# A change to a kernel

A Trainium2 kernel in raw Bass. Each change is traced through the code before it is run; then its result is given, and at the end why.

## The inputs

From the reference program:

~~~python
kernel_name = 'mk_early_fusion_embed_d1_tok_img768_r4_8785c7'
~~~

The reference program's inputs, by name, type and shape:

~~~text
x: float32 [64, 3, 224, 224]
x_txt: int32 [64, 77]
L0_tok_W: float32 [192, 768]
L0_tok_b: float32 [192]
L0_tok_class_token: float32 [192]
L0_tok_pos_emb: float32 [197, 192]
L0_txt_emb: float32 [8000, 192]
L0_txt_Wq: float32 [64, 192]
L0_txt_bq: float32 [192]
L0_txt_Wk: float32 [64, 192]
L0_txt_bk: float32 [192]
L0_txt_Wv: float32 [64, 192]
L0_txt_bv: float32 [192]
L0_txt_Wf: float32 [192, 192]
L0_txt_bf: float32 [192]
L0_txt_g1: float32 [192]
L0_txt_b1: float32 [192]
L0_txt_g2: float32 [192]
L0_txt_b2: float32 [192]
L0_attn_Wq: float32 [192, 256]
L0_attn_Wk: float32 [192, 256]
L0_attn_Wv: float32 [192, 256]
L0_attn_Wo: float32 [256, 192]
L0_attn_Wg: float32 [192, 192]
L0_ffn_ln_w: float32 [192]
L0_ffn_w_router: float32 [192, 16]
L0_ffn_wi: float32 [16, 192, 768]
L0_ffn_wo: float32 [16, 768, 192]
~~~

## The kernel

This version passes the check below. Parts that the changes do not touch are left out, as marked.

~~~python
from contextlib import ExitStack
import numpy as np
import concourse.bass as bass
from concourse import mybir
F32 = mybir.dt.float32
I32 = mybir.dt.int32
BF16 = mybir.dt.bfloat16
ALU = mybir.AluOpType
ACT = mybir.ActivationFunctionType
AX = mybir.AxisListType
ds = bass.ds
BATCH = 64
TXT = 77
IMG = 196
SEQ = 1 + IMG + TXT
D = 192
# ... lines 17 to 25 left out
GATHERS = 4
# ... lines 27 to 29 left out
LN_EPS = 1e-5
C_OFF = (0, 99, 197)
C_LEN = (99, 98, 77)
CH = 99
NC_ = 3
PADT = C_OFF[2] + CH
KD = D // 96
AH, AD = 4, 64
DIM = AH * AD
AT0, AT1, AT2 = 0, SEQ, SEQ + (SEQ - C_OFF[1])
ATW = AT2 + C_LEN[2]
EXP = 16
CAP = 64
REGION = BATCH * CAP
TILE = 128
TILES = -(-BATCH * SEQ // TILE) + EXP
TABLE = EXP * REGION + TILE
NO_ROW = 1 << 20
ROW = 2 * D + 4
# ... lines 49 to 52 left out
        self.engine, self.sem, self.base, self.n = engine, sem, 0, 0
    def step(self, instruction):
        instruction.then_inc(self.sem, 1)
        self.n += 1
    def settle(self):
        self.engine.wait_ge(self.sem, self.base + self.n)
    def enter(self, offset):
        self.outer, self.base, self.n = (self.base + self.n, self.base + self.n + offset, 0)
# ... lines 61 to 63 left out
        self.base, self.n = self.start + per_turn * turns, 0
# ... lines 65 to 73 left out
def text_phase(nc, io, txt, ident, sems):
    with ExitStack() as ctx:
        S = Scope(nc, ctx, "t")
        S.sem = lambda name: sems.sem(f"t_{name}")
# ... lines 78 to 83 left out
        rows = S.sb("rows", [TXT, 2, GATHERS, D])
# ... lines 85 to 110 left out
        ps_qk = S.ps("qk", [128, 512])
# ... lines 112 to 121 left out
        staged, projected, k_made = S.sem("staged"), S.sem("projected"), S.sem("k_made")
# ... lines 123 to 125 left out
        scored, topped, exp_done, normed = S.sem("scored"), S.sem("topped"), S.sem("exp_done"), S.sem("normed")
# ... lines 127 to 130 left out
        dve_chain, passed_dve, passed_pool = S.sem("dve_chain"), S.sem("passed_dve"), S.sem("passed_pool")
# ... lines 132 to 149 left out
        def _(sp):
# ... lines 151 to 167 left out
            def turn(n, b, pair, quad, p4):
                if p4 % 2 == 0 and within(b, 2):
                    spread(pair + 1, (p4 // 2 + 1) % 2)
# ... lines 171 to 174 left out
        def _(pool):
# ... lines 176 to 178 left out
            with pool.Fori(0, BATCH // (2 * GATHERS)) as j:
                for par in range(2):
# ... lines 181 to 185 left out
                    for g in range(GATHERS):
                        pool.indirect_dma_start(
                            out=rows[:, par, g, :], out_offset=None, in_=io["emb"],
                            in_offset=bass.IndirectOffsetOnAxis(ap=ids_now[:, par, g:g + 1], axis=0),
# ... lines 190 to 197 left out
            def turn(n, b, pair, quad, p4):
                if p4 % 2 and within(b, 4):
                    pool.wait_ge(v_projected, n + 1)
                    pool.wait_ge(normed, 4 * n)
                    carry(pool, passed_pool)
                    stage(pair + 2, b + 3, p4 // 2)
                for r in range(4):
                    pool.wait_ge(inverted, 4 * n + r + 1)
                    pool.tensor_tensor(probs[0:TXT, p4 % 2, r, :, :], probs[0:TXT, p4 % 2, r, :, :],
                                       rinv[:, p4 % 2, r, :].unsqueeze(2).to_broadcast([TXT, 3, TXT]),
                                       ALU.mult).then_inc(normed, 1)
# ... lines 209 to 221 left out
        def _(act):
            act.wait_ge(loaded, 16 * LOADS)
            def turn(n, b, pair, quad, p4):
                par = p4 % 2
                for r in range(4):
                    if r == 2 and within(b, 2):
                        if par:
                            k_relu(pair + 1, (p4 // 2 + 1) % 2)
                        else:
                            act.wait_ge(q_in[p4 // 2], 64 * quad + 64)
                            q_relu(pair + 1)
                    act.wait_ge(topped, 4 * n + r + 1)
                    for c in range(3):
                        e = act.activation(probs[0:TXT, par, r, c, :], ps_s[0:TXT, r, c * TXT:(c + 1) * TXT], ACT.Exp,
                                           bias=top[:, r, c:c + 1], accum_out=rsum[:, par, r, c:c + 1])
                    e.then_inc(exp_done, 1)
# ... lines 238 to 273 left out
        def _(pe):
# ... lines 275 to 297 left out
            def turn_probs(n, p4):
                for r in range(4):
                    pe.wait_ge(normed, 4 * n + r + 1)
                    for c in range(3):
                        hh = 3 * (r % 2) + c
# ... lines 303 to 316 left out
            def turn(n, b, pair, quad, p4):
                pe.wait_ge(q_in[p4 // 2], 64 * quad + 64)
                pe.wait_ge(k_made, pair + 1)
                for r in range(3):
                    pe.wait_ge(exp_done, 4 * n + r + 1)
                    scores(n, p4, r)
                pe.wait_ge(exp_done, 4 * n + 4)
                pe.wait_ge(v_read, n + 1)
                if within(b, 1):
                    project_v(((p4 + 1) // 2) % 2, (p4 + 1) % 2)
                scores(n, p4, 3)
                if within(b, 2):
                    if p4 % 2:
                        pe.wait_ge(q_made, pair + 2)
                    project(pair + 1, (p4 // 2 + 1) % 2, p4 % 2)
                if p4 or not isinstance(b, int) or b:
                    turn_probs(n - 1, (p4 + 3) % 4)
                if p4 or not isinstance(b, int) or b:
                    mix(n - 1, (p4 + 3) % 4)
            with pe.Fori(0, LAYERS) as layer:
# ... lines 337 to 344 left out
                with pe.Fori(0, FSTEPS // 2) as j:
                    for par in range(2):
                        pe.wait_ge(t_ready, layer * FSTEPS + 2 * j + par + 1)
                        lo, hi = tb[:, par, 0, :], tb[0:D1, par, 1, :]
# ... lines 349 to 358 left out
        def _(dve):
# ... lines 360 to 393 left out
            def turn(n, b, pair, quad, p4):
                for r in range(4):
                    dve.wait_ge(scored, 4 * n + r + 1)
                    if r == 2 and not (isinstance(b, int) and b < 2):
                        add_mixed(n - 2, b - 2)
                    if r == 3 and within(b, 1):
                        v_relu(n + 1, (p4 + 1) % 4)
                    dve.tensor_reduce(out=top[:, r, :], in_=ps_s[0:TXT, r, 0:3 * TXT].rearrange("p (c t) -> p c t", c=3),
                                      axis=AX.X, op=ALU.max, negate=True).then_inc(topped, 1)
                if p4 or not isinstance(b, int) or b:
                    copy_probs(n - 1)
                invert(n, p4 % 2, 0)
                invert(n, p4 % 2, 2)
# ... lines 407 to 422 left out
            def affine(aff, count, which, n, ready):
# ... lines 424 to 426 left out
                dve.tensor_scalar(var_eps[:], mv[:, :, 1], BN_EPS, None, ALU.add).then_inc(var_ready, 1)
# ... lines 428 to 432 left out
                dve.tensor_tensor(aff[:, 1, :], vecs[:, which + 1, :], shift[:], ALU.subtract).then_inc(ready, 1)
            LAYER_CHAIN = FSTEPS + 6
            with dve.Fori(0, LAYERS) as layer:
                ch.enter(layer * LAYER_CHAIN)
                start, base = ch.start, ch.base
                n0 = layer * BATCH
                dve.wait_ge(aff2_ready, layer + 1)
                dve.tensor_scalar(h[0:D1, 1, :], h[0:D1, 1, :], aff2[0:D1, 0, 1:2], aff2[0:D1, 1, 1:2],
                                  ALU.mult, ALU.add).then_inc(base_high, 1)
# ... lines 442 to 447 left out
                dve.sem_inc(passed_dve, 1)
                affine(aff1, BATCH, 1, 2 * layer + 1, aff1_ready)
                done = ch.n
                with dve.Fori(0, FSTEPS // 2) as j:
                    for par in range(2):
# ... lines 453 to 461 left out
                        dve.bn_stats(out=stats[0:D1, 1, ds(q, 1), :], in_=h[0:D1, 1, ds(q * FCOL, FCOL)]).then_inc(u_ready, 1)
                ch.base, ch.n = base, done + FSTEPS
                dve.wait_ge(u_ready, (layer + 1) * FSTEPS + 2)
                dve.sem_inc(passed_dve, 1)
# ... lines 466 to 468 left out
            with dve.Fori(0, BATCH // 2) as j:
                for par in range(2):
                    b = 2 * j + par
                    dve.wait_ge(y_turned, b + 1)
                    dve.tensor_copy(txt[:, ds(b, 1), :], ps_s[0:TXT, par, 0:D]).then_inc(y_stored, 1)
def carry(engine, sem):
    engine.sem_inc(sem, 1)
def fusion_phase(nc, io, out, txt, ident, rows_dram, table_dram, run, sems):
    with ExitStack() as ctx:
        S = Scope(nc, ctx, "f")
        S.sem = lambda name: sems.sem(f"f_{name}")
        xk = S.sb("patches", [128, 2, KP, 2 * CH])
        wt = S.sb("w_tok", [128, KP, D])
        posb = S.sb("pos_bias", [CH, 2, D])
# ... lines 483 to 489 left out
        lnw = S.sb("lnw", [CH, D])
        mask = S.sb("mask", [CH, ATW])
        tri = S.sb("tri", [CH, CH], BF16)
        ones = S.sb("ones", [CH, CH], BF16)
        rank = S.sb("rank", [CH, NC_, EXP])
        minus_half = S.sb("minus_half", [CH, NC_])
        pad_ids = S.sb("pad_ids", [128, TABLE // 128], I32)
        tid = S.sb("tid", [CH, NC_])
        tid_i = S.sb("tid_i", [CH, 2, NC_], I32)
        h = S.sb("h", [CH, 4, NC_, D])
        st1, st2 = S.sb("st1", [CH, NC_, 6]), S.sb("st2", [CH, NC_, 6])
        mv1, mv2 = S.sb("mv1", [CH, NC_, 2]), S.sb("mv2", [CH, NC_, 2])
        ve1, ve2 = S.sb("ve1", [CH, NC_]), S.sb("ve2", [CH, NC_])
        rs1, rs2, rms = S.sb("rs1", [CH, NC_]), S.sb("rs2", [CH, NC_]), S.sb("rms", [CH, NC_])
# ... lines 504 to 506 left out
        e_sb = S.sb("e", [128, 4, SEQ])
        r_sb = S.sb("r", [128, 4, SEQ])
        qk = S.sb("qk", [128, 2, 4, PADT])
        va = S.sb("va", [128, 2, NC_, AH, AD + 1])
        th = S.sb("th", [CH, 2, NC_, D])
        at = S.sb("at", [128, AH, ATW])
# ... lines 513 to 516 left out
        ln2 = S.sb("ln2", [CH, NC_, D])
        rt = S.sb("rt", [CH, 2, NC_, ROW])
        nT = S.sb("nT", [128, KD, PADT])
        best = S.sb("best", [CH, NC_])
        eq, less, ex = (S.sb(n, [CH, NC_, EXP]) for n in ("eq", "less", "ex"))
        esum = S.sb("esum", [CH, NC_])
        ranked = S.sb("ranked", [CH, NC_, EXP])
        first = S.sb("first", [CH, NC_])
        hot = S.sb("hot", [CH, NC_, EXP], BF16)
        at_cum, at_run = S.sb("at_cum", [CH, NC_, EXP]), S.sb("at_run", [CH, NC_, EXP])
        prio, place, over = (S.sb(n, [CH, NC_]) for n in ("prio", "place", "over"))
        slot0 = S.sb("slot0", [CH, NC_])
        slot = S.sb("slot", [CH, 2, NC_], I32)
        ob = S.sb("ob", [CH, 2, NC_, D])
        B = [S.ps(f"bank{n}", [128, 512]) for n in range(8)]
        loaded, made, filled = S.sem("loaded"), S.sem("made"), S.sem("filled")
        xk_in = [S.sem("xk_in0"), S.sem("xk_in1")]
        rows_out = [S.sem("rows_out0"), S.sem("rows_out1")]
        slots_out = [S.sem("slots_out0"), S.sem("slots_out1")]
        (tok_done, h_ready, text_ready, var1, rstd1, ln1, xT_turned, xT_lo, xT_hi, qk_done, qk_read, fm,
         vg_done, vg_ready, at_done, masked, num_done, o_ready, oT_turned, oT_ready, oT_high, y_done, h2_ready,
         var2, rstd2, rms_ready, l_ready, normed, base_ready, nT_turned, nT_ready, lg_done, ex_in, ex_ready,
         rp_ready, hot_ready, cum_done, slots_ready, ob_ready, pool_chain, chain, passed_dve, passed_pool) = (S.sem(n) for n in (
             "tok_done", "h_ready", "text_ready", "var1", "rstd1", "ln1", "xT_turned", "xT_lo", "xT_hi", "qk_done",
             "qk_read", "fm", "vg_done", "vg_ready", "at_done", "masked", "num_done", "o_ready", "oT_turned", "oT_ready", "oT_high",
             "y_done", "h2_ready", "var2", "rstd2", "rms_ready", "l_ready", "normed", "base_ready", "nT_turned",
             "nT_ready", "lg_done", "ex_in", "ex_ready", "rp_ready", "hot_ready", "cum_done", "slots_ready", "ob_ready",
             "pool_chain", "chain", "passed_dve", "passed_pool"))
# ... lines 545 to 557 stand in the diff
        @block.sync
        def _(sp):
            sp.dma_start(wt[:], io["w_tok"]).then_inc(loaded, 16)
            sp.dma_start(posb[:], io["pos_emb"]).then_inc(loaded, 16)
            sp.dma_start(bias[:], io["tok_bias"]).then_inc(loaded, 16)
            for t, n in ((wq, "a_wq"), (wk, "a_wk"), (wv, "a_wv"), (wg, "a_wg")):
# ... lines 564 to 566 left out
            sp.dma_start(lnw[:], io["ln_w"].partition_broadcast(CH)).then_inc(loaded, 16)
            sp.dma_start(mask[:], io["mask"]).then_inc(loaded, 16)
            sp.dma_start(rank[:], io["rank"]).then_inc(loaded, 16)
            sp.wait_ge(made, MADE)
            sp.dma_start(table_dram.rearrange("(p n) o -> p (n o)", p=128), pad_ids[:]).then_inc(filled, 16)
            def load_patches(b, p2):
                sp.wait_ge(tok_done, b + 1)
                carry(sp, passed_sp)
                sp.dma_start(xk[:, p2, :, :].rearrange("p k t -> p (k t)"),
                             io["patches"][ds(b, 1), :, :].rearrange("b p n -> (b p) n")).then_inc(xk_in[p2], 16)
            def store_rows(b, q):
                sp.wait_ge(ob_ready, b + 1)
                carry(sp, passed_sp)
                for n in range(NC_):
                    rows = slice(0, C_LEN[n])
                    sp.dma_start(rows_v[ds(b, 1), C_OFF[n]:C_OFF[n] + C_LEN[n], :].rearrange("b t n -> (b t) n"),
                                 rt[rows, q, n, :]).then_inc(rows_out[q], 16)
                    sp.dma_start(out[ds(b, 1), C_OFF[n]:C_OFF[n] + C_LEN[n], :].rearrange("b t n -> (b t) n"),
                                 ob[rows, q, n, :]).then_inc(rows_out[q], 16)
# ... lines 586 to 596 left out
            for q in range(2):
                sp.wait_ge(rows_out[q], 16 * 6 * (BATCH // 2))
        @block.gpsimd
        def _(pool):
            pool.memset(pad_ids[:], NO_ROW).then_inc(made, 1)
# ... lines 602 to 604 left out
                pool.memset(t[:], 0.0).then_inc(made, 1)
            pool.memset(va[:], 1.0).then_inc(made, 1)
            pool.memset(minus_half[:], -0.5).then_inc(made, 1)
            pool.memset(ones[:], 1.0).then_inc(made, 1)
            pool.iota(tid[:], [[CH, NC_]], base=0, channel_multiplier=1, allow_small_or_imprecise_dtypes=True).then_inc(made, 1)
            pool.wait_ge(made, MADE)
# ... lines 611 to 617 stand in the diff
                        pool.wait_ge(l_ready, i - 3)
                    pool.tensor_copy(h[0:TXT, p4, 2, :], txt[:, ds(i, 1), :].rearrange("p b n -> p (b n)")).then_inc(text_ready, 1)
                if c:
                    pool.wait_ge(var2, i - 2)
                    pool.tensor_tensor(rs2[:], ve2[:], minus_half[:], ALU.pow).then_inc(rstd2, 1)
                    pool.wait_ge(rstd2, i - 2)
                    ch.step(pool.tensor_tensor(ms1[:], mv2[:, :, 1], rs2[:], ALU.mult))
                    ch.settle()
                    ch.step(pool.tensor_tensor(ms2[:], ms1[:], rs2[:], ALU.mult))
                    ch.settle()
                    carry(pool, passed_pool)
                    ch.step(pool.tensor_scalar(ms3[:], ms2[:], 1e-6, None, ALU.add))
                    ch.settle()
                    pool.tensor_tensor(rms[:], ms3[:], minus_half[:], ALU.pow).then_inc(rms_ready, 1)
                if a:
                    pool.wait_ge(var1, i + 1)
                    pool.tensor_tensor(rs1[:], ve1[:], minus_half[:], ALU.pow).then_inc(rstd1, 1)
                if c:
                    q = 1 - p2
                    pool.wait_ge(normed, i - 2)
                    pool.tensor_tensor(rt[:, q, :, D:2 * D], h[:, (p4 + 1) % 4, :, :], ln2[:], ALU.add).then_inc(base_ready, 1)
                    pool.wait_ge(rp_ready, i - 2)
                    carry(pool, passed_pool)
                    for n in range(NC_):
                        mm = pool.tensor_scalar(ob[:, q, n, :], rt[:, q, n, 0:D], rt[:, q, n, 2 * D:2 * D + 1], None, ALU.mult)
# ... lines 643 to 649 stand in the diff
                        pool.indirect_dma_start(
                            out=table_dram, out_offset=bass.IndirectOffsetOnAxis(ap=slot[rows, q, n:n + 1], axis=0),
# ... lines 652 to 674 stand in the diff
                    for n in range(4):
                        act.wait_ge(qk_done, 4 * (i - 1) + n + 1)
                        act.wait_ge(fm, 4 * (i - 1) + n + 1)
                        act.activation(e_sb[:, n, :], B[3 + n][:, 0:SEQ], ACT.Exp)
                        act.activation(r_sb[:, n, :], B[3 + n][:, 0:SEQ], ACT.Relu).then_inc(qk_read, 1)
                if c:
                    act.wait_ge(nT_turned, i - 2)
                    act.activation(nT[0:96, 0, 0:SEQ], B[1][0:96, 0:SEQ], ACT.Copy)
                    act.activation(nT[0:96, 1, 0:SEQ], B[2][0:96, 0:SEQ], ACT.Copy).then_inc(nT_ready, 1)
                if b1:
                    act.wait_ge(vg_done, 4 * (i - 1) + 1)
                    act.activation(va[0:CH, q, 0:2, :, 0:AD], B[3][0:CH, :].rearrange("p (c h e) -> p c h e", c=2, h=AH), ACT.Copy)
                    act.wait_ge(vg_done, 4 * (i - 1) + 2)
                    act.activation(va[0:CH, q, 2, :, 0:AD], B[4][0:CH, 0:DIM].rearrange("p (h e) -> p h e", h=AH), ACT.Copy)
                    act.wait_ge(vg_done, 4 * (i - 1) + 3)
# ... lines 690 to 704 stand in the diff
            pe.wait_ge(loaded, 16 * LOADS)
            pe.wait_ge(made, MADE)
            pe.sem_inc(tok_done, 2)
            def tokens(i, p2):
                pe.wait_ge(h_ready, i + 1)
                pe.wait_ge(xk_in[p2], 16 * ((i - p2) // 2) + 16 if isinstance(i, int) else 8 * (i - p2) + 16)
# ... lines 711 to 714 left out
                mm.then_inc(tok_done, 1)
# ... lines 716 to 721 left out
            def attend(m, p2, projected):
                pe.wait_ge(fm, 4 * m + 8)
                for g in range(2):
                    for part in range(2):
                        for r in range(2):
                            n = 4 * g + 2 * part + r
                            bank = B[3 + n % 4]
                            if n >= 4:
                                pe.wait_ge(masked, 8 * m + n - 3)
                            elif projected:
                                pe.wait_ge(qk_read, 4 * (m + 1) + n + 1)
                            kh = qk[AD * r:AD * r + AD, p2, 2 + g, :]
                            qh = qk[AD * r:AD * r + AD, p2, g, :]
                            if part == 0:
                                mm = pe.matmul(bank[0:CH, 0:SEQ], kh[:, 0:CH], qh[:, 0:SEQ], start=True, stop=True)
                            else:
                                w1 = SEQ - C_OFF[1]
                                pe.matmul(bank[0:CH, 0:w1], kh[:, C_OFF[1]:C_OFF[1] + CH], qh[:, C_OFF[1]:SEQ], start=True, stop=True)
                                mm = pe.matmul(bank[0:CH, w1:w1 + C_LEN[2]], kh[:, C_OFF[2]:PADT], qh[:, C_OFF[2]:SEQ],
                                               start=True, stop=True)
                            mm.then_inc(at_done, 1)
            def queries_keys(m, p2, attended, finished):
                pe.wait_ge(xT_lo, m + 1)
                pe.wait_ge(xT_hi, m + 1)
                if finished:
                    pe.wait_ge(h2_ready, m - 1)
# ... lines 748 to 754 left out
            def values_gate(m, p2, attended):
                for n, (w, width, chunks) in enumerate(((wv, DIM, (0, 1)), (wv, DIM, (2,)), (wg, D, (0, 1)), (wg, D, (2,)))):
                    if attended:
                        pe.wait_ge(masked, 8 * (m - 1) + n + 5)
                    else:
                        pe.wait_ge(qk_read, 4 * m + n + 1)
# ... lines 761 to 765 left out
            def numerators(m, p2, projected):
                pe.wait_ge(masked, 8 * m + 8)
                if projected:
                    pe.wait_ge(vg_ready, m + 2)
                for n in range(NC_):
                    for hh in range(AH):
                        for jj in range(n + 1):
                            at0 = (AT0, AT1, AT2)[jj] + C_OFF[n] - C_OFF[jj]
                            mm = pe.matmul(B[3 + n][0:C_LEN[n], hh * (AD + 1):(hh + 1) * (AD + 1)],
                                           at[:, hh, at0:at0 + C_LEN[n]], va[:, p2, jj, hh, :],
                                           start=(jj == 0), stop=(jj == n))
                    mm.then_inc(num_done, 1)
            def counts(m):
                pe.wait_ge(hot_ready, m + 1)
                for n in range(NC_):
                    for jj in range(n + 1):
                        w = tri if jj == n else ones
                        pe.matmul(B[7][0:CH, n * EXP:(n + 1) * EXP], w[0:C_LEN[jj], :], hot[0:C_LEN[jj], jj, :],
                                  start=(jj == 0), stop=(jj == n))
                for jj in range(NC_):
# ... lines 786 to 805 stand in the diff
                    for n in range(NC_):
                        for k in range(KD):
# ... lines 808 to 815 stand in the diff
                if b2:
                    pe.wait_ge(o_ready, i - 1)
                    if a:
                        pe.wait_ge(xT_lo, i + 1)
                        pe.wait_ge(xT_hi, i + 1)
                    for k in range(2):
                        for n in range(NC_):
                            mm = pe.transpose(B[1 + k][:, C_OFF[n]:C_OFF[n] + C_LEN[n]],
# ... lines 824 to 831 stand in the diff
                    for n in range(NC_):
                        bank, col = (B[6], n * D) if n < 2 else (B[3], 0)
                        for k in range(2):
# ... lines 835 to 840 stand in the diff
            ch = Chain(dve, chain)
            dve.sem_inc(h_ready, 1)
            dve.sem_inc(fm, 4)
            dve.sem_inc(slots_ready, 1)
            dve.wait_ge(loaded, 16 * LOADS)
            dve.wait_ge(made, MADE)
            ch.step(dve.tensor_tensor(posb[:], posb[:], bias[:], ALU.add))
            ch.step(dve.tensor_copy(tri[:], mask[:, 0:CH]))
            ch.step(dve.tensor_scalar(run[:], rank[:, 0, :], -float(REGION), float(REGION * EXP - 1), ALU.mult, ALU.add))
            ch.settle()
            ch.step(dve.tensor_scalar(tid[:, 2:3], tid[:, 2:3], float(C_OFF[2] - 2 * CH - 0), None, ALU.add))
# ... lines 852 to 861 stand in the diff
                        mm = dve.bn_stats(out=st2[:, n, :], in_=h[:, hc, n, :])
                    ch.step(mm)
                    ch.settle()
                    carry(dve, passed_dve)
                    for n in range(NC_):
                        mm = dve.bn_aggr(out=mv2[:, n, :], in_=st2[:, n, :])
# ... lines 868 to 888 stand in the diff
                                      ALU.add).then_inc(h_ready, 1)
                    dve.wait_ge(h_ready, i + 2)
                    dve.wait_ge(text_ready, i + 1)
                    for n in range(NC_):
                        mm = dve.bn_stats(out=st1[:, n, :], in_=h[:, p4, n, :])
                    ch.step(mm)
                    ch.settle()
                    carry(dve, passed_dve)
                    for n in range(NC_):
                        mm = dve.bn_aggr(out=mv1[:, n, :], in_=st1[:, n, :])
# ... lines 899 to 915 stand in the diff
                        dve.wait_ge(xT_turned, i)
# ... lines 917 to 940 stand in the diff
                        num = B[3 + n][0:C_LEN[n], 0:AH * (AD + 1)].rearrange("p (h e) -> p h e", h=AH)
                        ch.step(dve.tensor_scalar(den[0:C_LEN[n], n, :], num[:, :, AD], 1e-6, None, ALU.max))
                        ch.settle()
                        ch.step(dve.reciprocal(rden[0:C_LEN[n], n, :], den[0:C_LEN[n], n, :]))
                        ch.settle()
                        mm = dve.tensor_tensor(o[0:C_LEN[n], n, :, :], num[:, :, 0:AD],
                                               rden[0:C_LEN[n], n, :].unsqueeze(2).to_broadcast([C_LEN[n], AH, AD]), ALU.mult)
                    mm.then_inc(o_ready, 1)
                if a:
                    dve.wait_ge(xT_turned, i + 1)
                    dve.tensor_copy(xT[0:96, p2, 1, 0:SEQ], B[2][0:96, 0:SEQ]).then_inc(xT_hi, 1)
                if b2:
# ... lines 953 to 976 stand in the diff
                                             in1=B[6][0:CH, 0:2 * D].rearrange("p (c n) -> p c n", c=2), op0=ALU.add, op1=ALU.mult)
                    ch.step(dve.scalar_tensor_tensor(out=gated[:, 2, :], in0=th[:, p2, 2, :], scalar=1.0, in1=B[3][0:CH, 0:D],
                                                     op0=ALU.add, op1=ALU.mult))
                    ch.settle()
# ... lines 981 to 997 stand in the diff
        S = Scope(nc, ctx, "m")
        S.sem = lambda name: sems.sem(f"m_{name}")
        wi0 = S.sb("wi0", [128, EXP, F])
        wir = S.sb("wir", [128, EXP, F // 2])
        wo = S.sb("wo", [128, EXP, FC, D])
# ... lines 1003 to 1008 left out
        rank = S.sb("rank", [1, EXP])
# ... lines 1010 to 1018 left out
        g = S.sb("rows", [TILE, N3, ROW])
# ... lines 1020 to 1031 left out
        rows_out = [S.sem(f"rows_out{n}") for n in range(N3)]
# ... lines 1033 to 1039 left out
        def _(sp):
            sp.dma_start(below[:], io["below"]).then_inc(small, 16)
            sp.dma_start(tnum[:], io["tnum"]).then_inc(small, 16)
            sp.dma_start(rank[:], io["rank"][0:1, 0, :]).then_inc(small, 16)
# ... lines 1044 to 1047 left out
            def load_ids(j, p):
# ... lines 1049 to 1052 left out
                sp.dma_start(idt[:, p:p + 1], table_dram[ds(off, TILE), :]).then_inc(ids_in[p], 16)
# ... lines 1054 to 1059 left out
        def _(pool):
# ... lines 1061 to 1063 left out
            def gather(t, j, p):
# ... lines 1065 to 1070 left out
                pool.indirect_dma_start(
                    out=g[:, p, :], out_offset=None, in_=rows_dram,
                    in_offset=bass.IndirectOffsetOnAxis(ap=ids_g[:, p:p + 1], axis=0),
                    bounds_check=BATCH * SEQ - 1, oob_is_err=False).then_inc(rows_in[p], 16)
            def scatter(t, j, p):
                if not isinstance(j, int) or j > 0:
                    pool.wait_ge(rows_out[p], 16 * j)
# ... lines 1078 to 1082 left out
                pool.indirect_dma_start(
                    out=out.rearrange("b t n -> (b t) n"), out_offset=bass.IndirectOffsetOnAxis(ap=ids_s[:, p:p + 1], axis=0),
                    in_=ob[:, p, :], in_offset=None,
                    bounds_check=BATCH * SEQ - 1, oob_is_err=False).then_inc(rows_out[p], 16)
# ... lines 1087 to 1098 left out
            for p in range(N3):
                pool.wait_ge(rows_out[p], 16 * GRP)
        @block.scalar
        def _(act):
# ... lines 1103 to 1106 left out
            def hT(t):
                act.wait_ge(h_turned, t + 1)
                act.activation(hidT[:, 0:3, :], ps_t[0][:, 0:FH].rearrange("p (f t) -> p f t", f=3), ACT.Copy).then_inc(hT_lo, 1)
            def x_copy(t):
# ... lines 1111 to 1113 left out
                act.activation(xr[D1:128, 1, :], ps_x[0:D1, TILE:2 * TILE], ACT.Copy).then_inc(x_ready, 1)
# ... lines 1115 to 1246 left out
def build(nc, io, out):
    with ExitStack() as ctx:
        S = Scope(nc, ctx, "g")
        rows_dram = nc.dram_tensor("token_rows", [BATCH * SEQ, ROW], F32, kind="Internal").ap()
        table_dram = nc.dram_tensor("expert_table", [TABLE, 1], I32, kind="Internal").ap()
        ident = S.sb("ident", [128, 128])
        run = S.sb("run", [CH, EXP])
# ... lines 1254 to 1262 left out
        with ExitStack() as texts:
            txt = Scope(nc, texts, "g").sb("txt", [TXT, BATCH, D])
# ... lines 1265 to 1335 left out
~~~

## The check

Each version is built for the chip and then run in the instruction-level simulator with its race detector on. The run must end, and the outputs must be finite and agree with the reference within bounds. A version can fail by a data race, a semaphore race, a deadlock, NaN or inf, wrong values, a read of memory that it has not written, or a refusal by the build. The simulator fills memory that was never written with NaN and refuses most reads of bytes that still belong to an earlier tile.

## Change 1, to the kernel above

~~~diff
--- before.py
+++ after.py
@@ -545,13 +545,13 @@
         LOADS = 12
         MADE = 14
         def turns(engine, turn):
-            for i in range(4):
-                turn(i, i, i >= 0, i >= 1, i >= 2, i >= 3)
-            with engine.Fori(0, BATCH // 4 - 1) as j:
+            for i in range(8):
+                turn(i, i % 4, True, i >= 1, i >= 2, i >= 3, i >= 4)
+            with engine.Fori(0, BATCH // 4 - 2) as j:
                 for k in range(4):
-                    turn(4 * j + 4 + k, k, True, True, True, True)
-            for i in range(BATCH, BATCH + 3):
-                turn(i, i % 4, False, i - 1 < BATCH, i - 2 < BATCH, True)
+                    turn(4 * j + 8 + k, k, True, True, True, True, True)
+            for i in range(BATCH, BATCH + 4):
+                turn(i, i % 4, False, i - 1 < BATCH, i - 2 < BATCH, i - 3 < BATCH, True)
         passed_sp = S.sem("passed_sp")
         block = ctx.enter_context(nc.Block())
         rows_v = rows_dram.rearrange("(b t) n -> b t n", t=SEQ)
@@ -611,7 +611,7 @@
             pool.wait_ge(loaded, 16 * LOADS)
             pool.wait_ge(filled, 16)
             ch = Chain(pool, pool_chain)
-            def turn(i, p4, a, b1, b2, c):
+            def turn(i, p4, a, b1, b2, c, d):
                 p2 = p4 % 2
                 if a:
                     if not isinstance(i, int) or i >= 4:
@@ -643,7 +643,9 @@
                     ch.step(mm)
                     ch.settle()
                     pool.tensor_tensor(ob[:, q, :, :], ob[:, q, :, :], rt[:, q, :, D:2 * D], ALU.add).then_inc(ob_ready, 1)
-                    pool.wait_ge(slots_ready, i - 1)
+                if d:
+                    q = p2
+                    pool.wait_ge(slots_ready, i - 2)
                     carry(pool, passed_pool)
                     for n in range(NC_):
                         rows = slice(0, C_LEN[n])
@@ -652,23 +654,23 @@
                             in_=tid_i[rows, q, n:n + 1], in_offset=None,
                             bounds_check=EXP * REGION - 1, oob_is_err=False).then_inc(slots_out[q], 16)
             PER = 4
-            for i in range(4):
-                turn(i, i, i >= 0, i >= 1, i >= 2, i >= 3)
+            for i in range(8):
+                turn(i, i % 4, True, i >= 1, i >= 2, i >= 3, i >= 4)
             done = ch.n
-            with pool.Fori(0, BATCH // 4 - 1) as j:
+            with pool.Fori(0, BATCH // 4 - 2) as j:
                 for k in range(4):
                     ch.base, ch.n = done + (4 * j + k) * PER, 0
-                    turn(4 * j + 4 + k, k, True, True, True, True)
+                    turn(4 * j + 8 + k, k, True, True, True, True, True)
                     assert ch.n == PER, ch.n
-            ch.base, ch.n = done + (BATCH - 4) * PER, 0
-            for i in range(BATCH, BATCH + 3):
-                turn(i, i % 4, False, i - 1 < BATCH, i - 2 < BATCH, True)
+            ch.base, ch.n = done + (BATCH - 8) * PER, 0
+            for i in range(BATCH, BATCH + 4):
+                turn(i, i % 4, False, i - 1 < BATCH, i - 2 < BATCH, i - 3 < BATCH, True)
             for q in range(2):
                 pool.wait_ge(slots_out[q], 16 * NC_ * (BATCH // 2))
         @block.scalar
         def _(act):
             act.wait_ge(made, MADE)
-            def turn(i, p4, a, b1, b2, c):
+            def turn(i, p4, a, b1, b2, c, d):
                 p2 = p4 % 2
                 if b1:
                     q = 1 - p2
@@ -690,15 +692,15 @@
                     act.activation(th[:, q, 0:2, :], B[5][0:CH, 0:2 * D].rearrange("p (c n) -> p c n", c=2), ACT.Tanh, scale=0.5)
                     act.wait_ge(vg_done, 4 * (i - 1) + 4)
                     act.activation(th[:, q, 2, :], B[6][0:CH, 0:D], ACT.Tanh, scale=0.5).then_inc(vg_ready, 1)
-                if c:
-                    act.wait_ge(ex_in, i - 2)
-                    act.activation(ex[:], less[:], ACT.Exp).then_inc(ex_ready, 1)
                 if a:
                     act.wait_ge(xT_turned, i + 1)
                     act.activation(xT[0:96, p2, 0, 0:SEQ], B[1][0:96, 0:SEQ], ACT.Copy).then_inc(xT_lo, 1)
                 if b2:
                     act.wait_ge(oT_turned, i - 1)
                     act.activation(oT[:, 0, 0:SEQ], B[1][:, 0:SEQ], ACT.Copy).then_inc(oT_ready, 1)
+                if c:
+                    act.wait_ge(ex_in, i - 2)
+                    act.activation(ex[:], less[:], ACT.Exp).then_inc(ex_ready, 1)
             turns(act, turn)
         @block.tensor
         def _(pe):
@@ -786,20 +788,22 @@
                     mm = pe.matmul(B[7][0:CH, NC_ * EXP:(NC_ + 1) * EXP], ones[0:C_LEN[jj], :], hot[0:C_LEN[jj], jj, :],
                                    start=(jj == 0), stop=(jj == NC_ - 1))
                 mm.then_inc(cum_done, 1)
-            def turn(i, p4, a, b1, b2, c):
+            def turn(i, p4, a, b1, b2, c, d):
                 p2 = p4 % 2
                 q2 = 1 - p2
                 if a:
                     tokens(i, p2)
                 if b1:
                     queries_keys(i - 1, q2, attended=b2, finished=c)
+                if b2:
+                    attend(i - 2, p2, projected=b1)
                 if c:
                     pe.wait_ge(normed, i - 2)
                     turned(rt[:, q2, :, :]).then_inc(nT_turned, 1)
-                if b2:
-                    attend(i - 2, p2, projected=b1)
                 if b1:
                     values_gate(i - 1, q2, attended=b2)
+                if b2:
+                    numerators(i - 2, p2, projected=b1)
                 if c:
                     pe.wait_ge(nT_ready, i - 2)
                     pe.wait_ge(slots_ready, i - 2)
@@ -808,8 +812,6 @@
                             mm = pe.matmul(B[7][0:CH, n * EXP:(n + 1) * EXP], nT[:, k, C_OFF[n]:C_OFF[n] + CH], wr[:, k, :],
                                            start=(k == 0), stop=(k == KD - 1))
                     mm.then_inc(lg_done, 1)
-                if b2:
-                    numerators(i - 2, p2, projected=b1)
                 if a:
                     pe.wait_ge(ln1, i + 1)
                     turned(ln).then_inc(xT_turned, 1)
@@ -824,8 +826,6 @@
                                               o[0:C_LEN[n], n, 2 * k:2 * k + 2, :].rearrange("p h e -> p (h e)"),
                                               ident[0:C_LEN[n], 0:C_LEN[n]])
                     mm.then_inc(oT_turned, 1)
-                if c:
-                    counts(i - 3)
                 if b2:
                     pe.wait_ge(oT_ready, i - 1)
                     pe.wait_ge(oT_high, i - 1)
@@ -835,6 +835,8 @@
                             mm = pe.matmul(bank[0:CH, col:col + D], oT[:, k, C_OFF[n]:C_OFF[n] + CH], wo[:, k, :],
                                            start=(k == 0), stop=(k == 1))
                     mm.then_inc(y_done, 1)
+                if c:
+                    counts(i - 3)
             turns(pe, turn)
         @block.vector
         def _(dve):
@@ -852,10 +854,16 @@
             ch.settle()
             ch.step(dve.tensor_scalar(tid[:], tid[:], -float(SEQ), None, ALU.add))
             ch.settle()
-            def turn(i, p4, a, b1, b2, c):
+            def turn(i, p4, a, b1, b2, c, d):
                 p2 = p4 % 2
                 q2 = 1 - p2
                 hc = (p4 + 1) % 4
+                def masks(first):
+                    for n in range(first, first + 4):
+                        hh, part = 2 * (n // 4) + n % 2, (n % 4) // 2
+                        dve.wait_ge(at_done, 8 * (i - 2) + n + 1)
+                        lo, hi = (AT0, AT1) if part == 0 else (AT1, ATW)
+                        dve.tensor_tensor(at[0:CH, hh, lo:hi], B[3 + n % 4][0:CH, 0:hi - lo], mask[:, lo:hi], ALU.mult).then_inc(masked, 1)
                 if c:
                     dve.wait_ge(h2_ready, i - 2)
                     for n in range(NC_):
@@ -868,21 +876,6 @@
                     ch.step(mm)
                     ch.settle()
                     dve.tensor_scalar(ve2[:], mv2[:, :, 1], LN_EPS, None, ALU.add).then_inc(var2, 1)
-                if c:
-                    dve.wait_ge(rstd2, i - 2)
-                    if not isinstance(i, int) or i > 3:
-                        dve.wait_ge(base_ready, i - 3)
-                    for n in range(NC_):
-                        mm = dve.tensor_scalar(ln2[:, n, :], h[:, hc, n, :], mv2[:, n, 0:1], rs2[:, n:n + 1], ALU.subtract, ALU.mult)
-                    mm.then_inc(l_ready, 1)
-                    dve.wait_ge(l_ready, i - 2)
-                    dve.wait_ge(rms_ready, i - 2)
-                    if not isinstance(i, int) or i >= 5:
-                        dve.wait_ge(rows_out[q2], 48 * (i - 3 - (1 - p2)) if not isinstance(i, int) else 96 * ((i - 3) // 2))
-                    for n in range(NC_):
-                        mm = dve.scalar_tensor_tensor(out=rt[:, q2, n, 0:D], in0=ln2[:, n, :], scalar=rms[:, n:n + 1],
-                                                      in1=lnw[:], op0=ALU.mult, op1=ALU.mult)
-                    mm.then_inc(normed, 1)
                 if a:
                     dve.wait_ge(tok_done, i + 3)
                     dve.tensor_tensor(h[:, p4, 0:2, :], B[0][0:CH, 0:2 * D].rearrange("p (c n) -> p c n", c=2), posb[:],
@@ -899,17 +892,51 @@
                     ch.step(mm)
                     ch.settle()
                     dve.tensor_scalar(ve1[:], mv1[:, :, 1], LN_EPS, None, ALU.add).then_inc(var1, 1)
+                if c:
+                    dve.wait_ge(rstd2, i - 2)
+                    if not isinstance(i, int) or i > 3:
+                        dve.wait_ge(base_ready, i - 3)
+                    for n in range(NC_):
+                        mm = dve.tensor_scalar(ln2[:, n, :], h[:, hc, n, :], mv2[:, n, 0:1], rs2[:, n:n + 1], ALU.subtract, ALU.mult)
+                    mm.then_inc(l_ready, 1)
                 if b1:
                     for n in range(4):
                         dve.wait_ge(qk_read, 4 * (i - 1) + n + 1)
                         dve.scalar_tensor_tensor(out=qk[:, q2, n, 0:SEQ], in0=e_sb[:, n, :], scalar=1.0, in1=r_sb[:, n, :],
                                                  op0=ALU.min, op1=ALU.add).then_inc(fm, 1)
                 if b2:
-                    for n in range(8):
-                        hh, part = 2 * (n // 4) + n % 2, (n % 4) // 2
-                        dve.wait_ge(at_done, 8 * (i - 2) + n + 1)
-                        lo, hi = (AT0, AT1) if part == 0 else (AT1, ATW)
-                        dve.tensor_tensor(at[0:CH, hh, lo:hi], B[3 + n % 4][0:CH, 0:hi - lo], mask[:, lo:hi], ALU.mult).then_inc(masked, 1)
+                    masks(0)
+                if c:
+                    dve.wait_ge(l_ready, i - 2)
+                    dve.wait_ge(rms_ready, i - 2)
+                    if not isinstance(i, int) or i >= 5:
+                        dve.wait_ge(rows_out[q2], 48 * (i - 3 - (1 - p2)) if not isinstance(i, int) else 96 * ((i - 3) // 2))
+                    for n in range(NC_):
+                        mm = dve.scalar_tensor_tensor(out=rt[:, q2, n, 0:D], in0=ln2[:, n, :], scalar=rms[:, n:n + 1],
+                                                      in1=lnw[:], op0=ALU.mult, op1=ALU.mult)
+                    mm.then_inc(normed, 1)
+                if b2:
+                    masks(4)
+                if d:
+                    wide = [CH, NC_, EXP]
+                    cum = B[7][0:CH, 0:NC_ * EXP].rearrange("p (c e) -> p c e", c=NC_)
+                    dve.wait_ge(cum_done, i - 3)
+                    dve.tensor_tensor(at_cum[:], cum, hot[:], ALU.mult)
+                    ch.step(dve.tensor_tensor(at_run[:], hot[:], run[:].unsqueeze(1).to_broadcast(wide), ALU.mult))
+                    ch.settle()
+                    dve.tensor_reduce(out=prio[:], in_=at_cum[:], axis=AX.X, op=ALU.add)
+                    ch.step(dve.tensor_reduce(out=place[:], in_=at_run[:], axis=AX.X, op=ALU.add))
+                    ch.step(dve.scalar_tensor_tensor(out=run[:], in0=B[7][0:CH, NC_ * EXP:(NC_ + 1) * EXP], scalar=float(CAP),
+                                                     in1=run[:], op0=ALU.min, op1=ALU.add))
+                    ch.step(dve.tensor_scalar(tid[:], tid[:], float(SEQ), None, ALU.add))
+                    ch.settle()
+                    dve.tensor_scalar(over[:], prio[:], CAP + 0.5, float(NO_ROW), ALU.is_gt, ALU.mult)
+                    ch.step(dve.tensor_tensor(slot0[:], prio[:], place[:], ALU.add))
+                    ch.settle()
+                    if not isinstance(i, int) or i >= 6:
+                        dve.wait_ge(slots_out[p2], 24 * (i - 4 - p2) if not isinstance(i, int) else 48 * ((i - 4) // 2))
+                    dve.tensor_copy(tid_i[:, p2, :], tid[:])
+                    dve.tensor_tensor(slot[:, p2, :], slot0[:], over[:], ALU.add).then_inc(slots_ready, 1)
                 if a:
                     dve.wait_ge(rstd1, i + 1)
                     if not isinstance(i, int) or i >= 1:
@@ -917,24 +944,6 @@
                     for n in range(NC_):
                         mm = dve.tensor_scalar(ln[:, n, :], h[:, p4, n, :], mv1[:, n, 0:1], rs1[:, n:n + 1], ALU.subtract, ALU.mult)
                     mm.then_inc(ln1, 1)
-                if c:
-                    lg = B[7][0:CH, 0:NC_ * EXP].rearrange("p (c e) -> p c e", c=NC_)
-                    wide = [CH, NC_, EXP]
-                    dve.wait_ge(lg_done, i - 2)
-                    ch.step(dve.tensor_reduce(out=best[:], in_=lg, axis=AX.X, op=ALU.max))
-                    ch.settle()
-                    dve.tensor_tensor(less[:], lg, best[:].unsqueeze(2).to_broadcast(wide), ALU.subtract).then_inc(ex_in, 1)
-                    ch.step(dve.tensor_tensor(eq[:], lg, best[:].unsqueeze(2).to_broadcast(wide), ALU.is_equal))
-                    ch.settle()
-                    ch.step(dve.tensor_tensor(ranked[:], eq[:], rank[:], ALU.mult))
-                    ch.settle()
-                    ch.step(dve.tensor_reduce(out=first[:], in_=ranked[:], axis=AX.X, op=ALU.max))
-                    ch.settle()
-                    dve.tensor_tensor(hot[:], rank[:], first[:].unsqueeze(2).to_broadcast(wide), ALU.is_equal).then_inc(hot_ready, 1)
-                    dve.wait_ge(ex_ready, i - 2)
-                    ch.step(dve.tensor_reduce(out=esum[:], in_=ex[:], axis=AX.X, op=ALU.add))
-                    ch.settle()
-                    dve.reciprocal(rt[:, q2, :, 2 * D:2 * D + 1].rearrange("p c o -> p (c o)"), esum[:]).then_inc(rp_ready, 1)
                 if b2:
                     for n in range(NC_):
                         dve.wait_ge(num_done, 3 * (i - 2) + n + 1)
@@ -953,24 +962,23 @@
                     dve.wait_ge(oT_turned, i - 1)
                     dve.tensor_copy(oT[:, 1, 0:SEQ], B[2][:, 0:SEQ]).then_inc(oT_high, 1)
                 if c:
-                    cum = B[7][0:CH, 0:NC_ * EXP].rearrange("p (c e) -> p c e", c=NC_)
-                    dve.wait_ge(cum_done, i - 2)
-                    dve.tensor_tensor(at_cum[:], cum, hot[:], ALU.mult)
-                    ch.step(dve.tensor_tensor(at_run[:], hot[:], run[:].unsqueeze(1).to_broadcast(wide), ALU.mult))
-                    ch.settle()
-                    dve.tensor_reduce(out=prio[:], in_=at_cum[:], axis=AX.X, op=ALU.add)
-                    ch.step(dve.tensor_reduce(out=place[:], in_=at_run[:], axis=AX.X, op=ALU.add))
-                    ch.step(dve.scalar_tensor_tensor(out=run[:], in0=B[7][0:CH, NC_ * EXP:(NC_ + 1) * EXP], scalar=float(CAP),
-                                                     in1=run[:], op0=ALU.min, op1=ALU.add))
-                    ch.step(dve.tensor_scalar(tid[:], tid[:], float(SEQ), None, ALU.add))
-                    ch.settle()
-                    dve.tensor_scalar(over[:], prio[:], CAP + 0.5, float(NO_ROW), ALU.is_gt, ALU.mult)
-                    ch.step(dve.tensor_tensor(slot0[:], prio[:], place[:], ALU.add))
-                    ch.settle()
-                    if not isinstance(i, int) or i >= 5:
-                        dve.wait_ge(slots_out[q2], 24 * (i - 3 - (1 - p2)) if not isinstance(i, int) else 48 * ((i - 3) // 2))
-                    dve.tensor_copy(tid_i[:, q2, :], tid[:])
-                    dve.tensor_tensor(slot[:, q2, :], slot0[:], over[:], ALU.add).then_inc(slots_ready, 1)
+                    lg = B[7][0:CH, 0:NC_ * EXP].rearrange("p (c e) -> p c e", c=NC_)
+                    wide = [CH, NC_, EXP]
+                    dve.wait_ge(lg_done, i - 2)
+                    ch.step(dve.tensor_reduce(out=best[:], in_=lg, axis=AX.X, op=ALU.max))
+                    ch.settle()
+                    dve.tensor_tensor(less[:], lg, best[:].unsqueeze(2).to_broadcast(wide), ALU.subtract).then_inc(ex_in, 1)
+                    ch.step(dve.tensor_tensor(eq[:], lg, best[:].unsqueeze(2).to_broadcast(wide), ALU.is_equal))
+                    ch.settle()
+                    ch.step(dve.tensor_tensor(ranked[:], eq[:], rank[:], ALU.mult))
+                    ch.settle()
+                    ch.step(dve.tensor_reduce(out=first[:], in_=ranked[:], axis=AX.X, op=ALU.max))
+                    ch.settle()
+                    dve.tensor_tensor(hot[:], rank[:], first[:].unsqueeze(2).to_broadcast(wide), ALU.is_equal).then_inc(hot_ready, 1)
+                    dve.wait_ge(ex_ready, i - 2)
+                    ch.step(dve.tensor_reduce(out=esum[:], in_=ex[:], axis=AX.X, op=ALU.add))
+                    ch.settle()
+                    dve.reciprocal(rt[:, q2, :, 2 * D:2 * D + 1].rearrange("p c o -> p (c o)"), esum[:]).then_inc(rp_ready, 1)
                 if b2:
                     dve.wait_ge(y_done, i - 1)
                     dve.scalar_tensor_tensor(out=gated[:, 0:2, :], in0=th[:, p2, 0:2, :], scalar=1.0,
@@ -981,17 +989,17 @@
                     dve.scalar_tensor_tensor(out=h[:, (p4 + 2) % 4, :, :], in0=gated[:], scalar=0.5, in1=h[:, (p4 + 2) % 4, :, :],
                                              op0=ALU.mult, op1=ALU.add).then_inc(h2_ready, 1)
             PER = 21
-            for i in range(4):
-                turn(i, i, i >= 0, i >= 1, i >= 2, i >= 3)
+            for i in range(8):
+                turn(i, i % 4, True, i >= 1, i >= 2, i >= 3, i >= 4)
             done = ch.n
-            with dve.Fori(0, BATCH // 4 - 1) as j:
+            with dve.Fori(0, BATCH // 4 - 2) as j:
                 for k in range(4):
                     ch.base, ch.n = done + (4 * j + k) * PER, 0
-                    turn(4 * j + 4 + k, k, True, True, True, True)
+                    turn(4 * j + 8 + k, k, True, True, True, True, True)
                     assert ch.n == PER, ch.n
-            ch.base, ch.n = done + (BATCH - 4) * PER, 0
-            for i in range(BATCH, BATCH + 3):
-                turn(i, i % 4, False, i - 1 < BATCH, i - 2 < BATCH, True)
+            ch.base, ch.n = done + (BATCH - 8) * PER, 0
+            for i in range(BATCH, BATCH + 4):
+                turn(i, i % 4, False, i - 1 < BATCH, i - 2 < BATCH, i - 3 < BATCH, True)
             ch.settle()
 def moe_phase(nc, io, out, ident, rows_dram, table_dram, run, sems):
     with ExitStack() as ctx:
~~~

### Trace

**1. The diff, hunk by hunk.**
- `turns`: 8 static turns, `Fori(0, BATCH // 4 - 2)`, 4 tail turns, new flag `d`.
- Pool: the slot scatter moves under `d` (`slot`, `tid_i`, `slots_out`, `slots_ready`); chain bases change.
- ACT: the Exp of `less` moves to the turn's end.
- PE: `attend` goes before the `rt` transposes (B1/B2), `numerators` before the logits (B7), `counts` last.
- DVE: masks are split 4+4; `ln2` and `normed` move behind the `a` block that writes `h`; routing (B7, `hot`, `less`) moves behind `oT_high`; slot work goes one turn later under `d`, parity `p2`.
- DVE loop bases follow the eight-turn prologue.

**2. Turn ranges.** Static turns cover i=0..7. The loop has j=0..13, i=8..63. The tail is 64..67. At 66, `c` handles image 63 and `d` image 62. At 67 only `d` is true, for image 63. Chain: the loop starts at `done`, runs 56 turns, and the tail base is `done + 56*PER`, with BATCH-8 = 56. The steps moved to `d` still run once in a loop turn, so 21 (DVE) and 4 (pool) hold. Closed.

**3. Slot counts.** `slots_ready` starts at 1, and `d` at turn i makes it i-2. The pool waits for `slots_ready, i - 2`: 2 at i=4, 65 at i=67. The PE logits at i=3 wait for 1, already there; at i=8 they wait for 6, given by the `d` block of turn 8. `slots_out[p2]` at i=6 wants 48, which is image 0's three DMAs; at i=8, 24*4 = 96, images 0 and 2; at i=9, 24*(9-4-1) = 96, images 1 and 3. Image i-4 has parity p2. Closed.

**4. `hot` and B7.** `counts(i-3)` ends PE turn i and makes `cum_done` i-2. DVE turn i+1 waits for `cum_done, (i+1) - 3`, reads B7 and `hot`, increments `slots_ready`, and only later rewrites `hot`. The logits of turn i+1 wait for that `slots_ready`. `counts` waits for `hot_ready, m + 1`, which follows the DVE reads of the logits. Closed.

**5. Is there a cycle in one steady turn, i=8?** PE: tokens, queries_keys, `attend(6)`, `rt` transposes on `normed` 6, values_gate, numerators, logits, xT, oT, y, counts. DVE: `normed` comes after `masks(0)`, which needs only the first four attend products. These need `qk_read` from ACT, which comes after queries_keys. The last four need `masked` from `masks(0)`. values_gate waits for `masked, 8*6 + n + 5`, given by `masks(4)`, with nothing from values_gate ahead of it. Logits need `slots_ready` 6, whose `cum_done` 5 came from PE turn 7. `ln1` and `o_ready` follow. ACT reaches `ex_in` after `oT_ready`; DVE makes `ex_in` after `oT_high`. `y_done` is ahead of counts. No cycle in the printed part.

**6. Banks B1/B2 and B3..B6.** The `rt` transposes reuse B1/B2 after y of turn 7 waited for `oT_ready` and `oT_high`. ACT reads them before `nT_ready`, which PE awaits before the xT transposes. `numerators` waits for `masked, 8*m + 8` and `vg_ready, m + 2`, so ACT has left B3..B6. y follows `o_ready`. queries_keys of turn 9 waits for `h2_ready` 7, from turn 8. Closed.

**7. `ln2`, `rs2`, `rms`, `less`/`ex`.** `ln2` is still written after `base_ready, i - 3`. Pool rewrites `rs2` and `rms` only after `var2`, which DVE raises after the previous turn's readers. `less` is rewritten only after `ex_ready` of the previous turn. `rt[:, q2]` keeps its `rows_out` wait: at i=8, 48*4 = 192, images 1 and 3, ahead of image 5. Closed.

**8. The four-slot `h`.** Question: who still reads slot `p4` when DVE turn i overwrites it? At i=8, slot 0 holds image 4. Its readers in turn 7 (hc = (3+1)%4 = 0) are the DVE `bn_stats` and `ln2` ops and, on the pool,
`pool.tensor_tensor(rt[:, q, :, D:2 * D], h[:, (p4 + 1) % 4, :, :], ln2[:], ALU.add).then_inc(base_ready, 1)`,
which raises `base_ready` to 5. The DVE write is
`dve.tensor_tensor(h[:, p4, 0:2, :], B[0]..., posb[:], ALU.add).then_inc(h_ready, 1)`.
Before the change `dve.wait_ge(base_ready, i - 3)`, value 5 at i=8, stood above this write in the same turn. After it, the wait stands below, with the `ln2` op.

**9. Does another wait close it?** Ahead of the write in turn 8, DVE waits for `h2_ready` 6 and its own chain, then `tok_done` 11. In turn 7 its waits on pool results are `rstd1` 8, `rstd2` 5, `rms_ready` 5, `text_ready` 8 and `base_ready` 4; the pool issues all of these before the image-4 base add, which itself waits for `normed` 5. `rows_out` and `slots_out` in turn 7 concern older images. `ex_ready`, `lg_done` and `y_done` come from ACT and PE, whose waits never name `base_ready` or `ob_ready`. `text_ready` 9, which would follow the pool add, is awaited after the `h` write. `l_ready`, which DVE itself raises, holds back the pool's own text copy, not the `h` write.

**10. The route through SP.** `tok_done` 11 needs `xk_in` for image 8, loaded by SP. SP also waits for `ob_ready` in `store_rows`. An order would exist only if `load_patches(8)` follows `store_rows(4)` in SP's program. The SP loop is left out. The printed wait in `load_patches(b)`, `tok_done, b + 1`, asks only for the tokens of image b-2, turn 6 here, and itself orders nothing against the pool in turn 7. The printed lines thus give no order. The first instance is i=4: write to slot 0 against the pool's read of image 0 in turn 3, `base_ready` 1.

**11. Is it a real overlap?** DVE and GpSimd are separate engines. The Trainium skill's big-picture page states that engines run in parallel and synchronize only through semaphores, so DVE reaching turn i says nothing about the pool's read being finished. Both touch partitions 0..98, chunks 0 and 1 of the same slot. In practice much DVE work separates the two, so the values could come out right, but a detector that works from waits need not accept that.

**12. Weighing.** Counts, parity, banks and progress all hold. The one fault on the printed lines is the `h` write moved above `base_ready, i - 3`, an unordered write after read between DVE and the pool. It first arises at turn 4. The remaining doubt is the hidden SP order, which could supply the order by chance. The forecast is a data race on `h`.

Verdict before the run: it fails with a data race (chance of passing: 29 in 100).

### Result

The version failed with a data race.

~~~text
RaceCondition: Single-core race (core 0)
WRITE(f_h) without proper synchronization with prior op READ(f_h) which is Pool instruction #826, but this WRITE is only synchronized with Pool instructions through #825.
Prior Instruction I-3508 :  PL TensorTensor wait:S[g_f_normed]>=1 out=[dt.float32@f_rt_set+192:[[2328, 99], [388, 3], [1, 192]]] in=[dt.float32@f_h_set:[[2304, 99], [1, 576]], dt.float32@f_ln2_set:[[576, 99], [1, 576]]] op=AluOpType.add  update:S[g_f_base_ready]++1
Current Instruction I-6500 : DVE TensorTensor wait:S[g_f_tok_done]>=7 out=[dt.float32@f_h_set:[[2304, 99], [1, 384]]] in=[dt.float32@f_bank0_set:[[512, 99], [1, 384]], dt.float32@f_pos_bias_set:[[384, 99], [1, 384]]] op=AluOpType.add  update:S[g_f_h_ready]++1
~~~

## Trying a fix

Step 8 found this fault: `tok_done` >= 7 is turn 4's `i + 3`, so DVE overwrites image 0's `h` slot while Pool #826, image 0's base add, still reads it. The write needs `base_ready, i - 3` ahead of it; the later wait stays where it is.

~~~diff
--- before.py
+++ after.py
@@ -878,4 +878,6 @@
                     dve.tensor_scalar(ve2[:], mv2[:, :, 1], LN_EPS, None, ALU.add).then_inc(var2, 1)
                 if a:
+                    if not isinstance(i, int) or i >= 4:
+                        dve.wait_ge(base_ready, i - 3)
                     dve.wait_ge(tok_done, i + 3)
                     dve.tensor_tensor(h[:, p4, 0:2, :], B[0][0:CH, 0:2 * D].rearrange("p (c n) -> p c n", c=2), posb[:],
~~~

At turn 4 the new wait asks for `base_ready` 1, which the base add of image 0 raises, and the loop keeps that distance. The pool reaches that add from `normed` and `var1` of turn i-1, both already issued by DVE, so no cycle arises and no chain count changes. The remaining risk is a second fault that this one hid, in the moved routing or slot work; the trace's counts speak against it. Chance of passing: 85 in 100.

The patched version failed with a data race.

~~~text
PsumBankConflict: PSUM bank conflict (core 0): DVE READ(f_bank6) and the earlier PE WRITE(f_bank6) both use PSUM bank 6, partitions 0-31, and nothing orders them: the earlier instruction is PE instruction #12268 and engine DVE is only synchronized with PE instructions through #12253. Two engines may not access one 2048-byte PSUM bank within the same 32-partition quadrant at the same time, reads included and whether or not their bytes overlap (here partitions 0-98 on PE and 0-98 on DVE): the bank is one single-ported RAM per partition and the hardware does not arbitrate. On trn2 the NEFF runs to completion and NRT reports TRAINIUM_NC_ERROR_TYPE_PSUM_COLLISION (NRT_EXEC_COMPLETED_WITH_ERR, code 1004), a colliding read can return corrupted data and a colliding Activation or DVE write is mostly dropped; measured for every pairing of a PE write, an Activation read or write and a DVE read or write in one block, clean across quadrants and across banks. Order the two with a semaphore wait, or put them on different banks. (neuron-cc's scheduler fences such pairs, in a pass concourse does not 
~~~

### A second try, on top of the first

The race on `h` is gone; another fault it hid now shows. The message, cut at its end, sets DVE's read of `f_bank6` against PE #12268, with DVE synchronized only through #12253. The 15 between fit turn 65: after y's last matmul, `counts(61)` issues 9, and `attend(63)` issues 6 up to the second product of n=3 into `B[6]`. The reader is turn 64's gating of image 62. Steady turns pass `h2_ready` in `queries_keys`; turn 65 has `b1` false and skips it. Before the change the `normed` wait stood ahead of `attend`; moving `attend` up set this off. The unprojected `attend` must wait for `h2_ready` m, 63, which image 62 gives; this covers `B[3]` too. The transposes need not move back.

~~~diff
--- before.py
+++ after.py
@@ -723,4 +723,6 @@
                 return mm
             def attend(m, p2, projected):
+                if not projected:
+                    pe.wait_ge(h2_ready, m)
                 pe.wait_ge(fm, 4 * m + 8)
                 for g in range(2):
~~~

Only turn 65 passes `projected` as false, so one wait is added. DVE raises `h2_ready` to 63 at the end of turn 64, after both gating reads, and needs only PE work of turn 64 and earlier for it, so no cycle arises. Before any later tail write to B3..B6 stands `masked` or `o_ready`. What remains is a third fault in the last turns or in a left-out line. Chance of passing: 86 in 100.

The patched version passed the check.

The pass confirms both waits together. The first was run alone and cleared the race on `h`; the second was not run without the first, and the patched version was not run on a chip. The patch cures both faults. The moved blocks stay where the change put them; the patch only orders the `h` write after the base add and `attend(63)` after turn 64's gating. The `h2_ready` wait could also stand in `turn` before `attend`. The first try says that the pool "still reads it"; the message reports only that nothing orders the two accesses.

## Why change 1 failed

The Trainium skill's big-picture page decides the first: engines synchronize only through semaphores. The order is missing on a chip too, but much DVE work separates the accesses; no run shows whether they ever overlap there. For the second, its PSUM page bars two engines from one bank and quadrant at once. At turn 65 the old order was indirect: DVE makes that `normed` after turn 64's gating.

The trace in hindsight. Steps 8 to 10 decided the first fault. Step 6 is false in "Closed": it tested `queries_keys of turn 9`, but not turn 65, where that call drops out with `b1`. There the products n = 0 to 3 of `attend` wait only for `fm` 260, raised before turn 64's `gated` reads. Step 12 is false where it says that the banks hold and in "The one fault on the printed lines": this is a second, and the patched version has a wait for it. Step 10 rested on the left-out SP loop; the first run settles that SP gives no order at turn 4.

To carry over. When a block is moved down past other accesses on the same engine, list the waits that go with it and test, for each buffer that those accesses touch, whether another wait still gives the order. When a block is moved up past a wait, test the buffers of that block in the same way. Repeat this in the first and the tail turns, where a flag may drop another wait that stood in for the moved one.
